# A change to a kernel

A Trainium2 kernel in raw Bass. Each change is traced through the code before it is run; then its result is given, and at the end why.

## The inputs

From the reference program:

~~~python
kernel_name = 'mk_vit_tower_d4_tok_img1024_r4_b042b9'
~~~

The reference program's inputs, by name, type and shape:

~~~text
x: float32 [16, 3, 112, 112]
L0_tok_W1: float32 [768, 256]
L0_tok_b1: float32 [256]
L0_tok_W2: float32 [256, 256]
L0_tok_b2: float32 [256]
L0_attn_Wq: float32 [512, 256]
L0_attn_Wkv_down: float32 [64, 256]
L0_attn_Wk_up: float32 [512, 64]
L0_attn_Wv_up: float32 [512, 64]
L0_attn_Wo: float32 [256, 512]
L0_ffn_Wg: float32 [256, 8]
L0_ffn_Ws1: float32 [256, 512]
L0_ffn_Ws3: float32 [256, 512]
L0_ffn_Ws2: float32 [512, 256]
L0_ffn_We1: float32 [8, 256, 512]
L0_ffn_We3: float32 [8, 256, 512]
L0_ffn_We2: float32 [8, 512, 256]
L1_attn_W1_q: float32 [64, 256]
L1_attn_W2_q: float32 [64, 256]
L1_attn_W1_k: float32 [64, 256]
L1_attn_W2_k: float32 [64, 256]
L1_attn_W_v: float32 [256, 256]
L1_attn_b_v: float32 [256]
L1_attn_W_out: float32 [256, 256]
L1_attn_b_out: float32 [256]
L1_ffn_w1: float32 [1024, 256]
L1_ffn_b1: float32 [1024]
L1_ffn_w2: float32 [256, 1024]
L1_ffn_b2: float32 [256]
L2_attn_Wq: float32 [256, 256]
L2_attn_bq: float32 [256]
L2_attn_Wk: float32 [256, 256]
L2_attn_bk: float32 [256]
L2_attn_Wv: float32 [256, 256]
L2_attn_bv: float32 [256]
L2_attn_Wo: float32 [256, 256]
L2_attn_bo: float32 [256]
L2_attn_conv_w: float32 [16, 16, 3]
L2_attn_conv_b: float32 [16]
L2_ffn_q_proj_w: float32 [128, 256]
L2_ffn_router_w: float32 [48, 128]
L2_ffn_aux_keys: float32 [1024, 128]
L2_ffn_aux_values: float32 [1024, 256]
L2_ffn_reliability_mask: float32 [1024]
L2_ffn_unc_w1: float32 [64, 256]
L2_ffn_unc_b1: float32 [64]
L2_ffn_unc_w2: float32 [1, 64]
L2_ffn_unc_b2: float32 [1]
L2_ffn_gate_w1: float32 []
L2_ffn_gate_bias: float32 []
L3_attn_Wq: float32 [256, 256]
L3_attn_Wk: float32 [256, 256]
L3_attn_Wv: float32 [256, 256]
L3_attn_Wo: float32 [256, 256]
L3_ffn_W_r: float32 [256, 256]
L3_ffn_W_k: float32 [256, 256]
L3_ffn_W_v: float32 [256, 256]
L3_ffn_mu_r: float32 [256]
L3_ffn_mu_k: float32 [256]
~~~

## The kernel

This version passes the check below. Parts that the changes do not touch are left out, as marked.

~~~python
from contextlib import ExitStack
from itertools import zip_longest
import numpy as np
import concourse.bass as bass
from concourse import mybir
ALU = mybir.AluOpType
ACT = mybir.ActivationFunctionType
AX = mybir.AxisListType
F32 = mybir.dt.float32
F16 = mybir.dt.float16
F8 = mybir.dt.float8e4
BF = mybir.dt.bfloat16
U32 = mybir.dt.uint32
P = 128
IMAGES = 16
# ... lines 16 to 18 left out
TILES = IMAGES // PAIR
LANES = 2
STEPS = TILES // LANES
VALID = PAIR * TOK
D = 256
DC = D // P
PATCH = 768
PC = PATCH // P
HEADS = 16
HD = D // HEADS
HPC = P // HD
# ... lines 30 to 37 left out
FF = 512
FFC = FF // P
EXPERTS = 8
BRANCHES = EXPERTS + 1
HALF = IMAGES * TOK // 2
UNITS = FFC * 2
EXPERT_WORDS = 2 * DC * FF + FFC * D
GRAIN = P
SIDES = P // GRAIN
SLOT_TILES = (2 * IMAGES * TOK + EXPERTS * (GRAIN - 1)) // GRAIN * GRAIN // P
GRAINS = SLOT_TILES * SIDES
# ... lines 49 to 54 stand in the diff
QC = QFF // P
KWIN = 8
KOUT = 6
BLOCKS = 9
KPAD = KOUT * BLOCKS + 2
# ... lines 60 to 70 left out
def tile_of(i, lane):
    return i * LANES + lane
def spread(ap, axis, n):
    out = ap.unsqueeze(axis)
    shape = list(out.shape)
    shape[axis] = n
    return out.broadcast_to(shape)
# ... lines 78 to 87 left out
class Chain:
    def __init__(self, eng, own):
        self.eng, self.own = eng, own
    def add(self, ins):
        self.own.n += 1
        ins.then_inc(self.own.sem, 1)
        return self.own.n
    def wait(self, n):
        self.eng.wait_ge(self.own.sem, n)
    def link(self, ins):
        self.wait(self.add(ins))
def lanes(i):
    return range(LANES) if i is not None else ()
# ... lines 101 to 103 left out
def rounds(eng, steps, before):
    through(zip_longest(before, steps(0, None)))
    for i in range(STEPS - 1):
        through(steps(i + 1, i))
    return steps(None, STEPS - 1)
def build(nc, a, out):
    with ExitStack() as ctx:
        def sb(name, shape, dt=F32):
            return ctx.enter_context(nc.sbuf_tensor(name, shape, dt))
        def sem(name):
            return ctx.enter_context(nc.semaphore(name))
        ps = ctx.enter_context(nc.psum_tensor("ps", [P, 8, 512], F32))
        def bank(lane, k):
            return ps[:, 4 * lane + k, :]
        def banks(lane, k, n):
            return ps[:, 4 * lane + k:4 * lane + k + n, :]
        class Carver:
            def __init__(self, base, size, dt=F32):
                self.base, self.size, self.dt, self.at = base, size, dt, 0
            def take(self, shape, dt=F32):
                n = int(np.prod(shape[1:]))
                words = n * mybir.dt.size(dt) // 4
                assert self.at + words <= self.size, (self.at, words, self.size)
                v = self.base[0:shape[0], self.at:self.at + words]
                self.at += words
                if dt != self.dt:
                    v = v.bitcast(dt)
                if len(shape) > 2:
                    names = [f"d{k}" for k in range(len(shape) - 1)]
                    v = v.rearrange(f"p ({' '.join(names)}) -> p {' '.join(names)}",
                                    **{k: s for k, s in zip(names, shape[1:])})
                return v
        experts = sb("experts", [P, EXPERTS * EXPERT_WORDS])
        common = sb("common", [P, EXPERT_WORDS])
        early_words = Carver(experts, EXPERTS * EXPERT_WORDS)
        early_words.at = (EXPERTS - 2) * EXPERT_WORDS
        common_words = Carver(common, EXPERT_WORDS)
        late = Carver(experts, EXPERTS * EXPERT_WORDS)
        homes = {"tokens": early_words, "tokens_out": early_words, "big": early_words, "lines": common_words,
                 "quant": late, "conv": late, "memory": late, "rope": late, "mix": late}
        LATE = ("quant", "conv", "memory", "rope", "mix")
        loads = {}
        def load(group, name, view=None, shape=None, dt=F32):
            src = a[name] if view is None else view
            shape = shape or list(src.shape)
            t = homes[group].take(shape, dt) if group in homes else sb("w_" + name, shape, dt)
            loads.setdefault(group, []).append((t, src))
            return t
# ... lines 152 to 159 left out
        ident = load("gate", "ident")
# ... lines 161 to 165 left out
        wg = load("gate", "gate", chunked("gate"))
        ramp = load("gate", "ramp")
        off_grid = load("gate", "off_grid")
        below = load("gate", "below")
        spill = load("gate", "spill")
        grains = load("gate", "grains")
        earlier_rows = load("gate", "earlier_rows")
        wl = load("lines", "line_w", chunked("line_w"))
        wv1 = load("lines", "line_v", chunked("line_v"))
# ... lines 175 to 183 stand in the diff
        qb2 = load("quant", "q_b2", rows("q_b2"))
        cwq = load("conv", "conv_wq", chunked("conv_wq"))
        cbq = load("conv", "conv_bq")
        cwk = load("conv", "conv_wk", chunked("conv_wk"))
        cbk = load("conv", "conv_bk")
# ... lines 189 to 192 left out
        taps = late.take([P, HEADS, 3])
# ... lines 194 to 202 left out
        rkT = late.take([RDP + 1, SLOTS])
# ... lines 204 to 221 left out
        h = sb("h", [P, TILES, D])
        stat = sb("stat", [P, LANES, nc.vector.BN_STATS_DIM])
        meanvar = sb("meanvar", [P, LANES, 2])
        rstd = sb("rstd", [P, LANES, 2])
        half_power = sb("half_power", [P, 1])
        eps = sb("eps", [P, 1])
        one = sb("one", [P, 1])
        spare = sb("spare", [P, LANES])
        credit = sb("credit", [P, 1])
        spare_late = sb("spare_late", [P, LANES])
        spare_act = sb("spare_act", [P, LANES])
        xn = sb("xn", [P, LANES, D])
        xT = sb("xT", [P, LANES, DC, P])
        vbd = sb("vbd", [P, LANES, PAIR, HPAIRS, 2, VW])
        smax = sb("smax", [P, LANES, HEADS])
        rden = sb("rden", [P, LANES, HEADS])
        on = sb("on", [P, LANES, BIG_D])
        oT = sb("oT", [P, LANES, BIG_C, P])
        y = sb("y", [P, LANES, D])
        padded_words = 3300
        padded = sb("padded", [P, padded_words])
        arena_words = 13600
        arena = sb("arena", [P, arena_words])
        x_slots = nc.dram_tensor("x_slots", [SPILL + 2 * TILES * (P - VALID), D], F32)
        y_slots = nc.dram_tensor("y_slots", [SPILL, D], F32)
        cut = Carver(padded, padded_words)
# ... lines 248 to 273 left out
        room_sems = {"room": sem("room")}
        ROOMS = ("big", "lines", "quant", "conv", "memory", "rope", "mix")
        early, late_part = Own(sem("dve_early")), Own(sem("dve_late"))
        own_pool = Own(sem("pool_own"))
        def all_read(dve, room, steps=STEPS):
            dve.wait_ge(room["room"], room.base + LANES * steps + LANES)
        def norm_stats(dve, s, chain, i, src=h, into=None):
            into = meanvar if into is None else into
            for l in range(LANES):
                n = chain.add(nc.vector.bn_stats(stat[:, l], src[:, tile_of(i, l)] if src is h else src[:, l]))
            chain.wait(n)
            nc.vector.memset(spare[:], 0.0)
            for l in range(LANES):
                nc.vector.bn_aggr(into[:, l], stat[:, l]).then_inc(s["stats"], 1)
        def norm_power(pool, s, i, lane):
            pool.wait_ge(s["stats"], s.done(i, lane))
            nc.gpsimd.tensor_tensor(rstd[:, lane, 0:1], meanvar[:, lane, 1:2], eps[:, 0:1],
                                    ALU.add).then_inc(s["veps"], 1)
            pool.wait_ge(s["veps"], s.done(i, lane))
            nc.gpsimd.tensor_tensor(rstd[:, lane, 1:2], rstd[:, lane, 0:1], half_power[:, 0:1],
                                    ALU.pow).then_inc(s["rstd"], 1)
        def norm_apply(dve, s, i, lane, into=None):
            dve.wait_ge(s["rstd"], s.done(i, lane))
            nc.vector.tensor_scalar(xn[:, lane] if into is None else into[:, tile_of(i, lane)], h[:, tile_of(i, lane)], meanvar[:, lane, 0:1],
                                    rstd[:, lane, 1:2], ALU.subtract, ALU.mult).then_inc(s["xn"], 1)
        def norm_start(dve, s, chain, nxt, into=None):
            if nxt == 0:
                norm_stats(dve, s, chain, nxt)
                for l in range(LANES):
                    norm_apply(dve, s, nxt, l, into)
            if nxt is not None and nxt + 1 < STEPS:
                norm_stats(dve, s, chain, nxt + 1)
        def norm_finish(dve, s, nxt, into=None):
# ... lines 307 to 311 left out
        def norm_powers(pool, s, i):
            for n in ((0, 1) if i == 0 else (i + 1,)):
                if n < STEPS:
                    for l in range(LANES):
                        norm_power(pool, s, n, l)
# ... lines 317 to 390 left out
        def project_out(pe, s, w, i, lane):
# ... lines 392 to 395 left out
            mm.then_inc(s["y_psum"], 1)
        def residual(dve, s, room, chain, bias, i, lane):
            dve.wait_ge(s["y_psum"], s.done(i, lane))
            n = tile_of(i, lane)
            src = bank(lane, 2)[:, 0:D]
            if bias is not None:
                chain.link(nc.vector.tensor_tensor(y[:, lane], src, bias[:], ALU.add))
                src = y[:, lane]
            nc.vector.tensor_tensor(h[:, n], h[:, n], src, ALU.add).then_inc(room["room"], 1)
        def load_group(sp, g):
            for t, src in loads[g]:
                sp.dma_start(t[:], src).then_inc(loaded[g], 16)
# ... lines 408 to 410 left out
        def load_expert(sp, into, x, signal):
            n = 2 * DC * FF
            sp.dma_start(into[:, 0:n], a["moe_up"][x].rearrange("p s c f -> p (s c f)")).then_inc(signal, 16)
            sp.dma_start(into[:, n:EXPERT_WORDS], a["moe_down"][x].rearrange("p f d -> p (f d)")).then_inc(signal, 16)
        def tokens_stage():
# ... lines 416 to 418 left out
            u_psum, hid_ready, y_psum = sem("tok_u"), sem("tok_hid"), sem("tok_y")
            y_room = sem("tok_y_room")
            def sync(sp):
                load_group(sp, "tokens")
                sp.dma_start(patches[:, 0:LANES], a["patches"][:, 0:LANES]).then_inc(first_in, 16)
                load_group(sp, "tokens_out")
                sp.dma_start(patches[:, LANES:TILES], a["patches"][:, LANES:TILES]).then_inc(patches_in, 16)
                for g in ("gate", "big"):
                    load_group(sp, g)
                sp.wait_ge(zeroed, 5)
# ... lines 429 to 433 left out
            def tensor(pe, before):
                need(pe, "tokens")
                def step(i):
# ... lines 437 to 447 left out
                    for l in range(LANES):
# ... lines 449 to 453 left out
                        mm.then_inc(y_psum, 1)
# ... lines 455 to 470 left out
            def vector(dve, before):
                need(dve, "tokens_out")
                with dve.Fori(0, STEPS) as i:
                    for l in range(LANES):
                        dve.wait_ge(y_psum, done(i, l))
# ... lines 476 to 480 left out
                nc.gpsimd.memset(credit[:], 0.0).then_inc(room_sems["room"], LANES)
            return dict(sync=sync, tensor=tensor, scalar=scalar, vector=vector, gpsimd=gpsimd)
        def big_stage():
# ... lines 484 to 498 left out
            def tensor(pe, before):
# ... lines 500 to 516 left out
                def steps(nxt, cur):
# ... lines 518 to 583 left out
                    for l in lanes(cur):
# ... lines 585 to 588 left out
                        mm.then_inc(e["y_psum"], 1)
# ... lines 590 to 630 left out
            def vector(dve, before):
# ... lines 632 to 637 left out
                ones.wait(early.n)
                first, second = Chain(dve, early), Chain(dve, late_part)
                def steps(nxt, cur):
                    if nxt is None:
                        all_read(dve, room, steps=STEPS - 1)
                    norm_start(dve, s, first, nxt)
                    yield
                    for l in lanes(cur):
# ... lines 646 to 648 left out
                        second.link(nc.vector.tensor_reduce(mx, sc, AX.X, ALU.max))
                        nc.vector.tensor_tensor(probs[:, l, :, 0:TOK].rearrange("p (m g) k -> p g m k", g=2), sc,
                                                spread(mx, 3, TOK), ALU.subtract).then_inc(e["shifted"], 1)
# ... lines 652 to 657 left out
                    for l in lanes(cur):
# ... lines 659 to 662 left out
                        second.link(nc.vector.reciprocal(rd, o[:, :, :, RANK]))
                        nc.vector.tensor_tensor(on[:, l].rearrange("p (m g d) -> p g m d", g=2, m=4),
                                                o[:, :, :, 0:RANK], spread(rd, 3, RANK), ALU.mult
# ... lines 666 to 673 left out
                    for l in lanes(cur):
                        dve.wait_ge(e["y_psum"], done(cur, l))
                        nc.vector.tensor_tensor(h[:, tile_of(cur, l)], h[:, tile_of(cur, l)],
                                                bank(l, 3)[:, 0:D], ALU.add).then_inc(room["room"], 1)
                    if nxt is None:
                        all_read(dve, room)
                return rounds(dve, steps, before)
            def gpsimd(pool):
# ... lines 682 to 687 stand in the diff
            xT_all = cut.take([P, TILES, DC, P])
            gated = cut.take([P, 2, HALF])
            gates = cut.take([P, TILES, EXPERTS])
            top = cut.take([P, TILES, 8])
            index = cut.take([P, TILES, 8], U32)
            place = cut.take([P, 2, TILES])
            chosen = cut.take([P, 2, TILES, EXPERTS])
            both = cut.take([P, TILES + 1, EXPERTS], BF)
            earlier16 = cut.take([P, P], BF)
            ones16 = cut.take([P, P], BF)
            left = cut.take([P, EXPERTS])
            filled = cut.take([P, EXPERTS, MOST])
            sizes = cut.take([P, EXPERTS])
            before_it = cut.take([P, EXPERTS, EXPERTS])
            begin = cut.take([P, EXPERTS])
            end = cut.take([P, EXPERTS])
            base = cut.take([P, TILES, EXPERTS])
            picked = cut.take([P, 2, TILES, EXPERTS])
            slot = cut.take([P, 2, TILES])
            slot_in = cut.take([P, 2, TILES], U32)
            slot_out = cut.take([P, 2, TILES], U32)
            passed = cut.take([1, GRAINS, EXPERTS])
            owner = cut.take([1, GRAINS])
            owner_index = cut.take([1, GRAINS], U32)
            total = cut.take([P, TILES])
            share = cut.take([P, 2, TILES])
            assert cut.at <= TILES * PC * P
# ... lines 715 to 723 stand in the diff
            s = Shared(norm_sems, NORMS.index("experts"))
            e = {k: sem("moe_" + k) for k in (
                "logit_psum", "gates", "tables", "both", "rank", "slots", "owner",
# ... lines 727 to 732 stand in the diff
                with eng.Fori(0, STEPS - 1) as i:
                    through(front(i + 1, i))
            def in_half(ap, half):
                n = TILES // 2
                v = ap[:, half * n:(half + 1) * n].rearrange("p t (b s) -> p t b s", b=PAIR)
                return v[:, :, :, 0:TOK]
            def sync(sp):
                sp.wait_ge(room_sems["room"], TILES + LANES)
                for x in range(EXPERTS - 2, EXPERTS):
                    load_expert(sp, expert(x), x, expert_in)
                def fetch(i):
                    if i >= AHEAD:
                        sp.wait_ge(e["xg_psum"], i - AHEAD + 1)
                    sp.dma_start(xg[:, i % AHEAD], x_slots[i * P:(i + 1) * P]).then_inc(xg_in[i % AHEAD], 16)
# ... lines 747 to 758 stand in the diff
            def tensor(pe, before):
                need(pe, "gate")
                def front(i, last):
                    yield
                    for l in range(LANES):
# ... lines 764 to 766 left out
                    for l in range(LANES):
                        pe.wait_ge(s["xT"], s.done(i, l))
                        if last is not None:
                            pe.wait_ge(e["gates"], done(last, l))
                        for c in range(DC):
                            mm = pe.matmul(bank(l, 1)[:, 0:EXPERTS], xT_all[:, tile_of(i, l), c], wg[:, c],
                                           start=(c == 0), stop=(c == DC - 1))
                        mm.then_inc(e["logit_psum"], 1)
                through(zip_longest(before, front(0, None)))
                for i in range(1, STEPS):
# ... lines 777 to 782 stand in the diff
                        pe.wait_ge(e["made"], unit - 1)
                    for side in range(2):
                        for c in range(DC):
                            at = (side * DC + c) * FF + f * P
# ... lines 787 to 808 stand in the diff
                owners = {}
                def half_of(g):
# ... lines 811 to 819 stand in the diff
                    mm.then_inc(e["xg_psum"], 1)
                def up(i):
                    for g in range(SIDES):
# ... lines 823 to 832 stand in the diff
                            for g in range(SIDES):
                                mm = pe.matmul(ps[half_of(g), 4 + 2 * (i % 2) + side, 0:FF], xgT[:, i % 2, c, half_of(g)],
                                               by_expert[:, owners[i * SIDES + g], at:at + FF],
                                               start=(c == 0), stop=(c == DC - 1))
# ... lines 837 to 851 stand in the diff
                            mm = pe.matmul(ps[half_of(g), 1, 0:D], madeT[:, i % 2, f, half_of(g)],
                                           by_expert[:, owners[i * SIDES + g], at:at + D],
                                           start=(f == 0), stop=(f == FFC - 1))
                    mm.then_inc(e["y_psum"], 1)
                turn(0)
                for i in range(SLOT_TILES + 2):
                    if i < SLOT_TILES:
                        up(i)
                    if 1 <= i <= SLOT_TILES:
                        turn_made(i - 1)
                    if i + 1 < SLOT_TILES:
# ... lines 863 to 868 stand in the diff
                    for l in range(LANES):
                        act.wait_ge(s["xT_psum"], s.done(i, l))
                        nc.scalar.copy(xT_all[:, tile_of(i, l)], bank(l, 0)[:, 0:D].rearrange("p (c t) -> p c t", c=DC)
                                       ).then_inc(s["xT"], 1)
                    yield
                    yield
                    for l in range(LANES):
                        act.wait_ge(e["logit_psum"], done(i, l))
                        nc.scalar.activation(gates[:, tile_of(i, l)], bank(l, 1)[:, 0:EXPERTS], ACT.Sigmoid
                                             ).then_inc(e["gates"], 1)
                opening(act, front, before)
                for unit in range(UNITS):
                    act.wait_ge(e["up"], unit + 1)
                    nc.scalar.activation(gated[:, unit % 2], ps[:, 4 + 2 * (unit % 2), 0:HALF], ACT.Silu
                                         ).then_inc(e["silu"], 1)
                def keep(i):
                    act.wait_ge(e["xg_psum"], i + 1)
                    nc.scalar.copy(xgT[:, i % 2], ps[:, 0, 0:D].rearrange("p (c t) -> p c t", c=DC)).then_inc(e["xgT"], 1)
                keep(0)
                for i in range(SLOT_TILES + 1):
                    if i < SLOT_TILES:
                        act.wait_ge(e["up"], UNITS + i + 1)
                        nc.scalar.activation(made[:, i % 2], ps[:, 4 + 2 * (i % 2)], ACT.Silu).then_inc(e["silu"], 1)
                    if i >= 1:
                        act.wait_ge(e["madeT_psum"], i)
                        nc.scalar.copy(madeT[:, (i - 1) % 2], ps[:, 2 + (i - 1) % 2].rearrange("p (f t) -> p f t", f=FFC)
                                       ).then_inc(e["madeT"], 1)
                    if i + 1 < SLOT_TILES:
                        keep(i + 1)
            def vector(dve, before):
                need(dve, "gate")
                first, second = Chain(dve, early), Chain(dve, late_part)
                def steps(nxt, cur):
                    norm_start(dve, s, first, nxt, kept)
                    yield
                    yield
                    for l in lanes(cur):
                        dve.wait_ge(e["gates"], done(cur, l))
                        second.add(nc.vector.max(top[:, tile_of(cur, l)], gates[:, tile_of(cur, l)]))
                    if cur is not None:
                        second.wait(late_part.n)
                    for l in lanes(cur):
                        n = tile_of(cur, l)
                        last = second.add(nc.vector.max_index(index[:, n], top[:, n], gates[:, n]))
                    if nxt is None:
                        second.wait(last)
# ... lines 915 to 919 left out
                chain.link(nc.vector.tensor_tensor(chosen, spread(spread(ramp[:], 1, TILES), 1, 2),
                                                   spread(place, 3, EXPERTS), ALU.is_equal))
                dve.wait_ge(e["tables"], 3)
                nc.vector.tensor_tensor(both[:, 0:TILES], chosen[:, 0], chosen[:, 1], ALU.add).then_inc(e["both"], 1)
                chain.link(nc.vector.tensor_tensor(total, top[:, :, 0], top[:, :, 1], ALU.add))
                chain.link(nc.vector.reciprocal(total, total))
                chain.link(nc.vector.tensor_scalar(total, total, 1.0 / 3.0, None, ALU.mult))
                chain.add(nc.vector.tensor_tensor(share, top[:, :, 0:2].rearrange("p t k -> p k t"), spread(total, 1, 2),
                                                  ALU.mult))
                dve.wait_ge(e["tables"], 4)
                def gate_common(unit):
                    f, half = unit // 2, unit % 2
                    dve.wait_ge(e["silu"], unit + 1)
                    side = ps[:, 4 + 2 * (unit % 2) + 1, 0:HALF].rearrange("p (t b s) -> p t b s", b=PAIR, s=TOK)
# ... lines 934 to 941 stand in the diff
                                                   ALU.is_gt))
                chain.link(nc.vector.tensor_reduce(left, filled, AX.X, ALU.add))
                chain.link(nc.vector.tensor_scalar(sizes, left, float(GRAIN), None, ALU.mult))
                chain.link(nc.vector.tensor_tensor(before_it, spread(sizes, 1, EXPERTS), below[:], ALU.mult))
                chain.link(nc.vector.tensor_reduce(begin, before_it, AX.X, ALU.add))
                chain.link(nc.vector.tensor_tensor(base, ps[:, 2, 0:TILES * EXPERTS].rearrange("p (t x) -> p t x", x=EXPERTS),
                                                   spread(begin, 1, TILES), ALU.add))
                chain.link(nc.vector.tensor_tensor(picked, chosen, spread(base, 1, 2), ALU.mult))
                chain.link(nc.vector.tensor_reduce(slot, picked, AX.X, ALU.add))
                nc.vector.tensor_tensor(slot_in, slot, spill[:], ALU.add).then_inc(e["slots"], 1)
                nc.vector.tensor_copy(slot_out, slot).then_inc(e["slots"], 1)
                chain.link(nc.vector.tensor_tensor(end, begin, sizes, ALU.add))
                chain.link(nc.vector.tensor_tensor(passed, spread(grains[0:1], 2, EXPERTS), spread(end[0:1], 1, GRAINS),
# ... lines 955 to 966 stand in the diff
                        nc.vector.tensor_tensor(made[:, i % 2], made[:, i % 2], ps[:, 4 + 2 * (i % 2) + 1], ALU.mult
# ... lines 968 to 986 stand in the diff
                    norm_powers(pool, s, i)
                nc.gpsimd.tensor_copy(earlier16, earlier_rows[:]).then_inc(e["tables"], 1)
                nc.gpsimd.memset(ones16, 1.0).then_inc(e["tables"], 1)
                nc.gpsimd.memset(both[:, TILES], 0.0).then_inc(e["tables"], 1)
                pads = hidden.rearrange("p f t (b s) -> p (f t b) s", b=PAIR)[:, :, TOK:SLOT]
                nc.gpsimd.memset(pads, 0.0).then_inc(e["tables"], 1)
                pool.wait_ge(e["slots"], 2)
                pool.wait_ge(x_cleared, 16)
                for t in range(TILES):
                    for k in range(2):
                        nc.gpsimd.indirect_dma_start(x_slots[:], bass.IndirectOffsetOnAxis(ap=slot_in[:, k, t:t + 1], axis=0),
# ... lines 998 to 1008 stand in the diff
            cut = Carver(arena, arena_words)
            v = {
                "scores": cut.take([P, LANES, HEADS, KPAD]),
                "probs": cut.take([P, LANES, HEADS, SLOT]),
# ... lines 1013 to 1019 left out
        def lines_stage():
# ... lines 1021 to 1024 left out
            lines = cut.take([P, LANES, 2 * HEADS, LINES])
            squares = cut.take([P, LANES, 2 * HEADS, LINES])
            norms = cut.take([P, LANES, 2 * HEADS])
            s = Shared(norm_sems, NORMS.index("lines"))
            t = Shared(attention_sems, ATTENTIONS.index("lines"))
            room = Shared(room_sems, ROOMS.index("lines"))
            e = {k: sem("line_" + k) for k in ("qk_psum", "qk", "norm", "minors", "clamped", "scale", "lines",
# ... lines 1032 to 1035 left out
            def tensor(pe, before):
                need(pe, "lines")
                def steps(nxt, cur):
# ... lines 1039 to 1072 left out
                    for l in lanes(nxt):
                        pe.wait_ge(e["lines"], done(nxt, l))
                        for g in range(2):
                            mm = pe.transpose(bank(l, 1)[0:LC, g * P:(g + 1) * P],
                                              lines[:, l, g * HEADS:(g + 1) * HEADS].rearrange("p h c -> p (h c)"),
# ... lines 1078 to 1083 left out
            def scalar(act, before):
                need(act, "lines")
# ... lines 1086 to 1112 left out
            def block_keys(eng, e, i, l, b, name):
                eng.wait_ge(e["kT"], done(i, l))
                keys = v["kT"][0:LC, l, 0, SLOT * b:SLOT * b + TOK]
                (nc.vector if name == "kbd_lo" else nc.gpsimd).tensor_tensor(
                    kbd(l)[:, b], spread(keys, 1, HEADS), spread(line_mask[:], 2, TOK),
                    ALU.mult).then_inc(e[name], 1)
            def vector(dve, before):
                need(dve, "lines")
                clear_probs(dve, probs)
                first, second = Chain(dve, early), Chain(dve, late_part)
# ... lines 1123 to 1129 stand in the diff
                        sc = scores[:, l, :, 0:TOK]
                        second.link(nc.vector.tensor_tensor(
                            sc.rearrange("p (g h) k -> p g h k", g=2),
                            banks(l, 2, 2)[:, :, 0:HPC * TOK].rearrange("p g (h k) -> p g h k", h=HPC),
                            spread(spread(causal[:], 1, HPC), 1, 2), ALU.add))
                        softmax_shift(dve, t, second, sc, probs[:, l, :, 0:TOK], cur, l)
                    yield
                    for l in lanes(nxt):
                        dve.wait_ge(e["minors"], done(nxt, l))
                        first.link(nc.vector.tensor_tensor(squares[:, l], lines[:, l], lines[:, l], ALU.mult))
                        nc.vector.tensor_reduce(norms[:, l], squares[:, l], AX.X, ALU.add).then_inc(e["norm"], 1)
                        dve.wait_ge(e["norm"], done(nxt, l))
                        first.link(nc.vector.tensor_scalar(norms[:, l], norms[:, l], 1e-24, None, ALU.max))
                        nc.vector.reciprocal(norms[:, l], norms[:, l]).then_inc(e["clamped"], 1)
                    yield
                    for l in lanes(cur):
                        normalise(dve, t, second, bv1, cur, l)
                    yield
                    for l in lanes(nxt):
                        dve.wait_ge(e["scale"], done(nxt, l))
                        first.add(nc.vector.tensor_tensor(squares[:, l, HEADS:], lines[:, l, HEADS:, ::-1],
                                                          spread(norms[:, l, HEADS:], 2, LINES), ALU.mult))
                        first.link(nc.vector.tensor_tensor(lines[:, l, 0:HEADS], lines[:, l, 0:HEADS],
                                                           spread(norms[:, l, 0:HEADS], 2, LINES), ALU.mult))
                        nc.vector.tensor_copy(lines[:, l, HEADS:], squares[:, l, HEADS:]).then_inc(e["lines"], 1)
# ... lines 1155 to 1171 stand in the diff
                        chain.link(nc.gpsimd.tensor_tensor(outer[:, l], spread(p[:, 0], 3, 4), spread(p[:, 1], 2, 4),
                                                           ALU.mult))
                        o = outer[:, l]
                        at = 0
                        for r in range(3):
                            ins = nc.gpsimd.tensor_tensor(lines[:, l, :, at:at + 3 - r], o[:, :, r, r + 1:4],
                                                          o[:, :, r + 1:4, r], ALU.subtract)
                            at += 3 - r
# ... lines 1180 to 1187 stand in the diff
            w8 = cut.take([P, QC, D], F8)
            b16 = cut.take([P, D], F16)
            y16 = cut.take([P, LANES, D], F16)
            s = Shared(norm_sems, NORMS.index("quant"))
            room = Shared(room_sems, ROOMS.index("quant"))
            e = {k: sem("quant_" + k) for k in ("up_lo", "up_hi", "h_lo", "h_hi", "w8", "y_psum")}
            QH = QC // 2
            def tensor(pe, before):
                need(pe, "quant")
                def steps(nxt, cur):
# ... lines 1198 to 1213 left out
                    for l in lanes(cur):
# ... lines 1215 to 1220 left out
                        mm.then_inc(e["y_psum"], 1)
# ... lines 1222 to 1237 left out
            def vector(dve, before):
                need(dve, "quant")
                first, second = Chain(dve, early), Chain(dve, late_part)
                def steps(nxt, cur):
                    if nxt is None:
                        all_read(dve, room, steps=STEPS - 1)
                    if nxt == 0:
                        norm_stats(dve, s, first, nxt)
                    else:
                        norm_start(dve, s, first, nxt)
# ... lines 1248 to 1255 left out
                    if cur is None:
                        yield
                        yield
                    if nxt == 0:
                        for l in lanes(nxt):
                            norm_apply(dve, s, nxt, l)
# ... lines 1262 to 1276 left out
                    for l in lanes(cur):
                        dve.wait_ge(e["w8"], 2)
                        dve.wait_ge(e["y_psum"], done(cur, l))
# ... lines 1280 to 1289 left out
        def conv_stage():
# ... lines 1291 to 1388 left out
            def block_keys(eng, i, l, c, name):
                eng.wait_ge(e["kpad"], done(i, l))
                (nc.vector if name == "kbd_lo" else nc.gpsimd).tensor_tensor(
                    kbd(l, c), spread(kpad[:, l, c], 3, HPC), spread(spread(head_mask[:], 1, KPAD), 1, PAIR),
                    ALU.mult).then_inc(e[name], 1)
            def vector(dve, before):
# ... lines 1395 to 1400 left out
                chain.wait(n)
                chain.link(nc.vector.tensor_tensor(mix[:, 0], mix[:, 0], mix[:, 1], ALU.add))
                nc.vector.tensor_tensor(mix[:, 0], mix[:, 0], mix[:, 2], ALU.add).then_inc(e["band"], 1)
                first, second = Chain(dve, early), Chain(dve, late_part)
                def steps(nxt, cur):
# ... lines 1406 to 1409 left out
                    for l in lanes(cur):
# ... lines 1411 to 1417 left out
                        second.wait(n)
# ... lines 1419 to 1455 left out
        def memory_stage():
# ... lines 1457 to 1464 left out
            gate = cut.take([P, TILES])
# ... lines 1466 to 1536 left out
            def scalar(act, before):
# ... lines 1538 to 1564 left out
                nc.scalar.activation(gate, flat(logvar), ACT.Sigmoid, scale=scalars[:, 1:2], bias=scalars[:, 2:3]
                                     ).then_inc(e["gate"], 1)
            def vector(dve, before):
                need(dve, "memory")
                first, second = Chain(dve, early), Chain(dve, late_part)
                def steps(nxt, cur):
# ... lines 1571 to 1577 left out
                    for l in lanes(cur):
# ... lines 1579 to 1582 left out
                        second.wait(n)
# ... lines 1584 to 1613 left out
                    if nxt is not None:
                        first.wait(n)
# ... lines 1616 to 1618 left out
                    if nxt is not None:
                        first.wait(n)
# ... lines 1621 to 1626 left out
                    for l in lanes(cur):
                        dve.wait_ge(e["found_psum"], done(cur, l))
                        second.link(nc.vector.reciprocal(total[:, l:l + 1], total[:, l:l + 1]))
                        nc.vector.tensor_scalar(found[:, tile_of(cur, l)], bank(l, 2)[:, 0:D], total[:, l:l + 1], None,
                                                ALU.mult).then_inc(room["room"], 1)
# ... lines 1632 to 1649 left out
                dve.wait_ge(e["gate"], 1)
# ... lines 1651 to 1654 left out
                chain.wait(early.n)
# ... lines 1656 to 1663 left out
        def rope_stage():
# ... lines 1665 to 1745 left out
            def block_keys(eng, i, l, c, name):
                eng.wait_ge(e["kT"], done(i, l))
                (nc.vector if name == "kbd_lo" else nc.gpsimd).tensor_tensor(
                    kbd(l, c), spread(images(v["kT"][:, l, c]), 2, HPC),
                    spread(spread(head_mask[:], 2, TOK), 1, PAIR), ALU.mult).then_inc(e[name], 1)
            def vector(dve, before):
                need(dve, "rope")
                clear_probs(dve, probs)
                first, second = Chain(dve, early), Chain(dve, late_part)
# ... lines 1755 to 1799 left out
        def mix_stage():
# ... lines 1801 to 1818 left out
            def sync(sp):
                with sp.Fori(0, STEPS) as i:
                    for l in range(LANES):
                        for b in range(PAIR):
                            sp.wait_ge(e["h"], done(i, l))
                            sp.dma_start(out[i * (LANES * PAIR) + (PAIR * l + b)],
                                         h[SLOT * b:SLOT * b + TOK, tile_of(i, l)]).then_inc(stored, 16)
                sp.wait_ge(stored, 16 * IMAGES)
# ... lines 1827 to 1871 left out
            def vector(dve, before):
# ... lines 1873 to 1876 left out
                first = Chain(dve, early)
# ... lines 1878 to 1941 left out
def lay_out(x):
# ... lines 1943 to 1956 left out
    up = np.stack([np.concatenate([t["L0_ffn_We1"], t["L0_ffn_Ws1"][None]]),
# ... lines 1958 to 1960 left out
    causal = np.zeros((P, TOK), f)
# ... lines 1962 to 1969 left out
    line_mask = np.zeros((LC, HEADS), f)
    for r in range(LC):
        line_mask[r, r // LINES] = signs[r % LINES]
    head_mask = (np.arange(P)[:, None] // HD == np.arange(HPC)[None]).astype(f)
# ... lines 1974 to 2036 left out
~~~

## The check

Each version is built for the chip and then run in the instruction-level simulator with its race detector on. The run must end, and the outputs must be finite and agree with the reference within bounds. A version can fail by a data race, a semaphore race, a deadlock, NaN or inf, wrong values, a read of memory that it has not written, or a refusal by the build. The simulator fills memory that was never written with NaN and refuses most reads of bytes that still belong to an earlier tile.

## Change 1, to the kernel above

~~~diff
--- before.py
+++ after.py
@@ -49,6 +49,7 @@
 MOST = -(-IMAGES * TOK // GRAIN)
 SPILL = GRAINS * GRAIN
 AHEAD = 4
+EARLY = 3
 LINES = 6
 LC = HEADS * LINES
 QFF = 1024
@@ -175,9 +176,9 @@
         bv1 = load("lines", "line_bv", rows("line_bv"))
         wo1 = load("lines", "line_o", chunked("line_o"))
         bo1 = load("lines", "line_bo", rows("line_bo"))
-        causal = load("lines", "causal")
-        line_mask = load("lines", "line_mask")
-        head_mask = load("lines", "head_mask")
+        causal = load("gate", "causal")
+        line_mask = load("gate", "line_mask")
+        head_mask = load("gate", "head_mask")
         qw1 = load("quant", "q_w1", chunked("q_w1"))
         qb1 = load("quant", "q_b1")
         qw2 = load("quant", "q_w2", chunked("q_w2"))
@@ -682,6 +683,7 @@
                 for i in range(STEPS):
                     norm_powers(pool, s, i)
             return dict(tensor=tensor, scalar=scalar, vector=vector, gpsimd=gpsimd)
+        routed = {}
         def experts_stage():
             cut = Carver(arena, arena_words)
             kept = cut.take([P, TILES, D])
@@ -715,9 +717,7 @@
             cut.at = TILES * PC * P
             hidden = cut.take([P, FFC, TILES, P])
             xg = cut.take([P, AHEAD, D])
-            over = Carver(arena, arena_words)
-            over.at = TILES * PC * P
-            back = over.take([P, 2, TILES, D])
+            back = Carver(arena, arena_words).take([P, 2, TILES, D])
             xgT = xT
             made = on
             madeT = oT
@@ -727,6 +727,7 @@
                 "sent", "xg_psum", "xgT", "up", "silu", "made", "madeT_psum", "madeT", "y_psum", "y")}
             xg_in = [sem(f"moe_xg_in{k}") for k in range(AHEAD)]
             y_out = [sem(f"moe_y_out{k}") for k in range(LANES)]
+            free = (1, 2, 3, 4, 5, 6, 7, 0)
             got = [sem(f"moe_got{i}") for i in range(STEPS)]
             def opening(eng, front, before):
                 through(zip_longest(before, front(0, None)))
@@ -747,12 +748,12 @@
                 sp.wait_ge(e["sent"], 16 * 2 * TILES)
                 for i in range(AHEAD - 1):
                     fetch(i)
-                sp.wait_ge(e["y_psum"], TILES)
+                sp.wait_ge(e["up"], UNITS)
                 load_group(sp, "lines")
                 for i in range(SLOT_TILES):
                     if i + AHEAD - 1 < SLOT_TILES:
                         fetch(i + AHEAD - 1)
-                    sp.wait_ge(e["y"], TILES + i + 1)
+                    sp.wait_ge(e["y"], EARLY + i + 1)
                     sp.dma_start(y_slots[i * P:(i + 1) * P], y[:, i % LANES]).then_inc(y_out[i % LANES], 16)
                 for g in LATE:
                     load_group(sp, g)
@@ -777,6 +778,14 @@
                     through(front(i, i - 1))
                 pe.wait_ge(common_in, 32)
                 pe.wait_ge(e["gates"], TILES)
+                pe.wait_ge(e["tables"], 3)
+                pe.wait_ge(e["both"], 1)
+                n = (TILES + 1) * EXPERTS
+                pe.matmul(ps[:, 2, 0:n], earlier16, both.rearrange("p t x -> p (t x)"), start=True, stop=False)
+                for t in range(TILES):
+                    mm = pe.matmul(ps[:, 2, (t + 1) * EXPERTS:n].rearrange("p (t x) -> p t x", x=EXPERTS),
+                                   ones16, spread(both[:, t], 1, TILES - t), start=False, stop=(t == TILES - 1))
+                mm.then_inc(e["rank"], 1)
                 for unit in range(UNITS):
                     f, half = unit // 2, unit % 2
                     if unit >= 2:
@@ -787,22 +796,15 @@
                             mm = pe.matmul(ps[:, 4 + 2 * (unit % 2) + side, 0:HALF], common[:, at:at + P],
                                            in_half(xT_all[:, :, c], half), start=(c == 0), stop=(c == DC - 1))
                     mm.then_inc(e["up"], 1)
-                    if unit == 1:
-                        pe.wait_ge(e["tables"], 3)
-                        pe.wait_ge(e["both"], 1)
-                        n = (TILES + 1) * EXPERTS
-                        pe.matmul(ps[:, 2, 0:n], earlier16, both.rearrange("p t x -> p (t x)"), start=True, stop=False)
-                        for t in range(TILES):
-                            mm = pe.matmul(ps[:, 2, (t + 1) * EXPERTS:n].rearrange("p (t x) -> p t x", x=EXPERTS),
-                                           ones16, spread(both[:, t], 1, TILES - t), start=False, stop=(t == TILES - 1))
-                        mm.then_inc(e["rank"], 1)
-                for t in range(TILES):
-                    pe.wait_ge(e["made"], UNITS)
+                def common_down(t):
                     for f in range(FFC):
                         at = 2 * DC * FF + f * D
-                        mm = pe.matmul(ps[:, t, 0:D], hidden[:, f, t], common[:, at:at + D],
+                        mm = pe.matmul(ps[:, free[t], 0:D], hidden[:, f, t], common[:, at:at + D],
                                        start=(f == 0), stop=(f == FFC - 1))
                     mm.then_inc(e["y_psum"], 1)
+                pe.wait_ge(e["made"], UNITS)
+                for t in range(EARLY):
+                    common_down(t)
                 pe.wait_ge(e["owner"], 1)
                 pe.wait_ge(expert_in, 32 * EXPERTS)
                 by_expert = experts[:].rearrange("p (x w) -> p x w", x=EXPERTS)
@@ -811,9 +813,7 @@
                     return slice(g * GRAIN, (g + 1) * GRAIN)
                 def turn(i):
                     pe.wait_ge(xg_in[i % AHEAD], 16 * (i // AHEAD + 1))
-                    if i == 0:
-                        pe.wait_ge(e["y"], 1)
-                    else:
+                    if i > 0:
                         pe.wait_ge(e["xgT"], i)
                     for c in range(DC):
                         mm = pe.transpose(ps[:, 0, c * P:(c + 1) * P], xg[:, i % AHEAD, c * P:(c + 1) * P], ident[:])
@@ -823,10 +823,7 @@
                         n = i * SIDES + g
                         owners[n] = pe.value_load(owner_index[0:1, n:n + 1], min_val=0, max_val=EXPERTS - 1)
                     pe.wait_ge(e["xgT"], i + 1)
-                    if i < 2:
-                        pe.wait_ge(e["y"], TILES)
-                    else:
-                        pe.wait_ge(e["made"], UNITS + i - 1)
+                    pe.wait_ge(e["made"], UNITS + i - 1)
                     for side in range(2):
                         for c in range(DC):
                             at = (side * DC + c) * FF
@@ -837,15 +834,16 @@
                     mm.then_inc(e["up"], 1)
                 def turn_made(i):
                     pe.wait_ge(e["made"], UNITS + i + 1)
-                    if i >= 2:
+                    if i < 2:
+                        pe.wait_ge(e["y"], EARLY)
+                    else:
                         pe.wait_ge(e["madeT"], i - 1)
                     for f in range(FFC):
                         mm = pe.transpose(ps[:, 2 + i % 2, f * P:(f + 1) * P], made[:, i % 2, f * P:(f + 1) * P], ident[:])
                     mm.then_inc(e["madeT_psum"], 1)
                 def down(i):
                     pe.wait_ge(e["madeT"], i + 1)
-                    if i >= 1:
-                        pe.wait_ge(e["y"], TILES + i)
+                    pe.wait_ge(e["y"], EARLY + i)
                     for f in range(FFC):
                         at = 2 * DC * FF + f * D
                         for g in range(SIDES):
@@ -863,6 +861,8 @@
                         turn(i + 1)
                     if i >= 2:
                         down(i - 2)
+                for t in range(EARLY, TILES):
+                    common_down(t)
             def scalar(act, before):
                 need(act, "gate")
                 def front(i, last):
@@ -934,8 +934,6 @@
                     nc.vector.tensor_tensor(in_half(hidden[:, f], half),
                                             gated[:, unit % 2].rearrange("p (t b s) -> p t b s", b=PAIR, s=TOK),
                                             side, ALU.mult).then_inc(e["made"], 1)
-                gate_common(0)
-                gate_common(1)
                 dve.wait_ge(e["rank"], 1)
                 counts = ps[:, 2, TILES * EXPERTS:(TILES + 1) * EXPERTS]
                 chain.link(nc.vector.tensor_tensor(filled, spread(counts, 2, MOST), spread(grains[:, 0:MOST], 1, EXPERTS),
@@ -955,12 +953,14 @@
                                                    ALU.is_ge))
                 chain.link(nc.vector.tensor_reduce(owner, passed, AX.X, ALU.add))
                 nc.vector.tensor_scalar(owner_index, owner, float(EXPERTS - 1), None, ALU.min).then_inc(e["owner"], 1)
-                for unit in range(2, UNITS):
+                for unit in range(UNITS):
                     gate_common(unit)
-                for t in range(TILES):
-                    dve.wait_ge(e["y_psum"], t + 1)
-                    nc.vector.scalar_tensor_tensor(out=h[:, t], in0=ps[:, t, 0:D], scalar=1.0 / 3.0, in1=h[:, t],
+                def add_common(t, tiles):
+                    dve.wait_ge(e["y_psum"], tiles + t + 1)
+                    nc.vector.scalar_tensor_tensor(out=h[:, t], in0=ps[:, free[t], 0:D], scalar=1.0 / 3.0, in1=h[:, t],
                                                    op0=ALU.mult, op1=ALU.add).then_inc(e["y"], 1)
+                for t in range(EARLY):
+                    add_common(t, 0)
                 for i in range(SLOT_TILES + 2):
                     if i < SLOT_TILES:
                         dve.wait_ge(e["silu"], UNITS + i + 1)
@@ -968,19 +968,13 @@
                                                 ).then_inc(e["made"], 1)
                     if i >= 2:
                         n = i - 2
-                        dve.wait_ge(e["y_psum"], TILES + n + 1)
+                        dve.wait_ge(e["y_psum"], EARLY + n + 1)
                         if n >= LANES:
                             dve.wait_ge(y_out[n % LANES], 16 * (n // LANES))
                         nc.vector.tensor_copy(y[:, n % LANES], ps[:, 1, 0:D]).then_inc(e["y"], 1)
-                dve.wait_ge(e["y"], TILES)
-                for t in range(0, TILES, LANES):
-                    dve.wait_ge(got[t // LANES], 16 * 2 * LANES)
-                    for k in range(2):
-                        for l in range(LANES):
-                            n = chain.add(nc.vector.scalar_tensor_tensor(
-                                out=h[:, t + l], in0=back[:, k, t + l], scalar=share[:, k, t + l:t + l + 1],
-                                in1=h[:, t + l], op0=ALU.mult, op1=ALU.add))
-                        chain.wait(n)
+                for t in range(EARLY, TILES):
+                    add_common(t, SLOT_TILES)
+                dve.wait_ge(e["y"], SLOT_TILES + TILES)
             def gpsimd(pool):
                 need(pool, "gate")
                 for i in range(STEPS):
@@ -998,11 +992,23 @@
                                                      kept[:, t], None).then_inc(e["sent"], 16)
                 for k in range(LANES):
                     pool.wait_ge(y_out[k], 16 * SLOT_TILES // LANES)
-                for t in range(TILES):
+            def fetch_back(pool, i):
+                for l in range(LANES):
                     for k in range(2):
+                        t = tile_of(i, l)
                         nc.gpsimd.indirect_dma_start(back[:, k, t], None, y_slots[:],
                                                      bass.IndirectOffsetOnAxis(ap=slot_out[:, k, t:t + 1], axis=0)
-                                                     ).then_inc(got[t // LANES], 16)
+                                                     ).then_inc(got[i], 16)
+            def add_back(dve, chain, i):
+                dve.wait_ge(got[i], 16 * 2 * LANES)
+                for k in range(2):
+                    for l in range(LANES):
+                        t = tile_of(i, l)
+                        n = chain.add(nc.vector.scalar_tensor_tensor(
+                            out=h[:, t], in0=back[:, k, t], scalar=share[:, k, t:t + 1], in1=h[:, t],
+                            op0=ALU.mult, op1=ALU.add))
+                    chain.wait(n)
+            routed["fetch"], routed["add"] = fetch_back, add_back
             return dict(sync=sync, tensor=tensor, scalar=scalar, vector=vector, gpsimd=gpsimd)
         second_words = LANES * (HEADS * (KPAD + SLOT) + HPAIRS * P)
         def small_buffers():
@@ -1123,7 +1129,11 @@
                 def steps(nxt, cur):
                     if nxt is None:
                         all_read(dve, room, steps=STEPS - 1)
-                    norm_start(dve, s, first, nxt)
+                    if nxt == 0:
+                        routed["add"](dve, first, 0)
+                        norm_stats(dve, s, first, 0)
+                        for l in lanes(nxt):
+                            norm_apply(dve, s, nxt, l)
                     yield
                     for l in lanes(cur):
                         dve.wait_ge(t["scores"], t.done(cur, l))
@@ -1155,17 +1165,23 @@
                     for l in lanes(nxt):
                         block_keys(dve, e, nxt, l, 0, "kbd_lo")
                     yield
+                    if nxt is not None and nxt + 1 < STEPS:
+                        routed["add"](dve, first, nxt + 1)
+                        norm_stats(dve, s, first, nxt + 1)
+                    for l in lanes(cur):
+                        residual(dve, t, room, second, bo1, cur, l)
                     norm_finish(dve, s, nxt)
-                    for l in lanes(cur):
-                        residual(dve, t, room, second, bo1, cur, l)
                     if nxt is None:
                         all_read(dve, room)
                 return rounds(dve, steps, before)
             def gpsimd(pool):
                 need(pool, "lines")
                 chain = Chain(pool, own_pool)
+                routed["fetch"](pool, 0)
+                routed["fetch"](pool, 1)
+                for l in range(LANES):
+                    norm_power(pool, s, 0, l)
                 for i in range(STEPS):
-                    norm_powers(pool, s, i)
                     for l in range(LANES):
                         pool.wait_ge(e["qk"], done(i, l))
                         p = flat[:, l].rearrange("p (s h c) -> p s h c", s=2, c=4)
@@ -1180,8 +1196,15 @@
                             if r < 2:
                                 chain.add(ins)
                         ins.then_inc(e["minors"], 1)
+                    if i == 0:
+                        routed["fetch"](pool, 2)
                     for l in range(LANES):
                         block_keys(pool, e, i, l, 1, "kbd_hi")
+                    if i == 0:
+                        routed["fetch"](pool, 3)
+                    if i + 1 < STEPS:
+                        for l in range(LANES):
+                            norm_power(pool, s, i + 1, l)
             return dict(tensor=tensor, scalar=scalar, vector=vector, gpsimd=gpsimd)
         def quant_stage():
             cut = late
~~~

### Trace

**1. The diff in order.**
- `EARLY = 3` is added.
- `causal`, `line_mask` and `head_mask` move from group `lines` to `gate`.
- A dict `routed` is added.
- `back` moves from arena word 6144 to word 0.
- `free` maps common tiles to banks 1..7,0.
- Sync: `load_group(sp,"lines")` now waits `up`>=UNITS, and the y store waits `EARLY+i+1`.
- PE: the rank matmuls (bank 2) move ahead of the units. Common down is split into 3 early and 5 late tiles. The waits of `turn`, `up`, `turn_made` and `down` change.
- DVE: all `gate_common` calls follow the owner work, `add_common` is split, and the add of `back` leaves the stage.
- Pool: the fetch of `back` leaves the stage.
- Lines stage: DVE and Pool call `routed["add"]` and `routed["fetch"]`, and `norm_power` and `residual` are reordered.

**2. Group moves and `common`.** `lines` lives in `common_words`, and late `common_down` still reads words from `2*DC*FF` = 2048 on. Could the early load overwrite them? Only wl, wv1, bv1, wo1 and bo1 remain. With 256-column matrices and 256-word rows they take 512+512+256+512+256 = 2048 words, ending where the down weights begin. The width of `line_w` is not printed, but it would have to exceed 256 columns to cross. The up half 0..2047 is last read by unit 7, and `sp.wait_ge(e["up"], UNITS)` covers that. The three masks get small tiles of their own, loaded with `gate`.

**3. PE banks, opening.** Rank writes bank 2 after `both`>=1. DVE reads it into `filled` and `base` through `chain.link` before any `gate_common`. PE waits `made`>=8 before common tile 1 writes bank 2, so that is ordered. Nothing DVE needs for `both` depends on `up`, so there is no cycle.

**4. PE banks, the loop.**
- `turn(0)` writes bank 0, last read by the xT copies. PE waited on those before the logits.
- `up(0)` waits `made`>=7 for banks 4,5 (unit 6). `up(1)` waits 8 for banks 6,7 (unit 7). `up(2)` waits 9.
- `turn_made(0)` and `turn_made(1)` wait `y`>=3 for banks 2 and 3. `down(0)` waits `y`>=3 for bank 1, and `down(n)` waits 3+n.
- At the end, `turn_made(SLOT_TILES-1)` waited for every `made`, so banks 4..7 are free for tiles 3..6. Bank 0 for tile 7 was freed by the last `xgT`.

**5. Counts.** `y_psum` goes to 3, then 3+SLOT_TILES, then SLOT_TILES+8. `add_common(t, SLOT_TILES)` waits SLOT_TILES+t+1, matching the t+1 common tiles then finished. The sync store waits 3+i+1 = slot tile i copied. The final `y` wait equals SLOT_TILES+TILES. These agree.

**6. Can DVE and Pool deadlock in lines?** Pool fetches 0 and 1, then waits stats(0). DVE waits got[0], produces stats(0) and applies it. DVE then needs got[1] for stats(1). Pool runs minors(0), fetch 2, `kbd_hi`, fetch 3 and `norm_power(1)`. At step 1 DVE needs got[2], already issued. No cycle appears, and each `got[i]` receives 4×16 = 64, as waited.

**7. `back` at word 0: old contents.** `back` is 2·8·256 = 4096 words, 0..4095. It covers `kept` (0..2047) and `xT_all` (2048..4095). `pool.wait_ge(y_out[k], ...)` follows the expert tiles, which follow the scatters (`sent`) and the common ups. The old readers are finished.

**8. `back` at word 0: new neighbours.** `back` now stays live into the lines stage. `small_buffers` begins with `cut = Carver(arena, arena_words)`, then `"scores": cut.take([P, LANES, HEADS, KPAD])` and `"probs": cut.take([P, LANES, HEADS, SLOT])`. KPAD = 6·9+2 = 56, so scores is 2·16·56 = 1792 words, 0..1791. SLOT is 64 (two slots fill 128 partitions), so probs is 2048 words, 1792..3839. Both lie inside `back`. The lines that bind `scores` and `probs` in `lines_stage` are left out. The stage uses those names together with `v["kT"]`, so this reading is likely but not printed.

**9. First access under that reading.** `clear_probs(dve, probs)` runs at the start of the lines vector code, after `dve.wait_ge(e["y"], SLOT_TILES + TILES)`. Pool meanwhile waits only for `need(pool, "lines")` and `y_out`, then issues `routed["fetch"](pool, 0)`. That writes `back[:,0,0:2]` at words 0..511 and `back[:,1,0:2]` at 2048..2559, the latter inside probs. Does anything order the clear with the DMA? `y_out` completes from stores needing `y` of 3+SLOT_TILES at most, not DVE's later clear, and DVE first waits `got[0]` after the clear. A write-write race follows if the pad columns are what is cleared.

**10. Later trips.** In `steps(1, 0)` DVE writes `scores` for cur=0 near the top, but `routed["add"](dve, first, 2)` comes at the end of that step and reads words 1024..1535. Fetch 2 was issued on Pool after minors(0), with no wait on or by the scores write. The DMA and the scores write are unordered, and the values would be lost too. Fetch 3 and its add in `steps(2, 1)` repeat this.

**11. `slot_out` and `share`.** Both remain in the arena below word 6144 (`assert cut.at <= TILES * PC * P`) and above `gated` at 4096. They are now read during lines: `slot_out` by fetches 0..3, `share` by adds up to `steps(2,1)`. Formerly both were dead before lines began. `second_words` = 2·(16·120+HPAIRS·128) suggests buffers of lines extend past probs, into them. The layout is left out, so this only adds weight.

**12. Weighing.** The expert schedule, the counts and the `common` reuse hold. The arena placement does not: `back` shares words with `scores` and `probs` while fetched and added in the very stage that uses them. The first clash expected is the `clear_probs` write against the first gather, then scores against fetch 2. Wrong values would follow only if the detector stayed silent. The doubt is the left-out binding of `scores` and `probs`. The forecast is a data race.

Verdict before the run: it fails with a data race (chance of passing: 30 in 100).

### Result

The version failed with a data race.

~~~text
RaceCondition: Single-core race (core 0)
WRITE(arena) without proper synchronization with prior op WRITE(arena) that updates moe_got0 to 32, but this WRITE only waited on moe_got0 >= 0. The prior op is SDMA packets on SWDGE queue 0 (qPoolDynamic) engines 0,1,2,3,4,5,6,7,8,9,10,11,12,13,14,15 (#17 on engine 0).
Prior Instruction I-422 :  PL DMACopy out=[dt.float32@arena_set+2048:[[13600, 128], [1, 256]]] in=[dt.float32@y_slots_set:[[256, 2560], [1, 256]], dt.uint32@arena_set+5764:[[13600, 128], [1, 1]], R[Pool_last_index_420]] queue=qPoolDynamic mode=Copy oob_is_err=True cce_op=AluOpType.bypass single_packet=False ant_dge_precooked=False  update:S[moe_got0]+=16
Current Instruction I-6992 : DVE Memset wait:S[loaded_lines]>=80 out=[dt.float32@arena_set+1792:[[13600, 128], [1, 2048]]] mode=Const constant=0  update:S[dve_early]++1
~~~

## Trying a fix

Step 9 found it: current `I-6992` clears `probs` at 1792, length 2048; prior `I-422` gathers `back[:, 1, 0]` at 2048, and the clear waits for `moe_got0` 0, not 32. Steps 10 and 11 name the likely further clashes. `back`, `slot_out` and `share` need homes outside `arena`.

~~~diff
--- before.py
+++ after.py
@@ -708,15 +708,15 @@
             slot = cut.take([P, 2, TILES])
             slot_in = cut.take([P, 2, TILES], U32)
-            slot_out = cut.take([P, 2, TILES], U32)
+            slot_out = sb("routed_slots", [P, 2, TILES], U32)[:]
             passed = cut.take([1, GRAINS, EXPERTS])
             owner = cut.take([1, GRAINS])
             owner_index = cut.take([1, GRAINS], U32)
             total = cut.take([P, TILES])
-            share = cut.take([P, 2, TILES])
+            share = sb("routed_share", [P, 2, TILES])[:]
             assert cut.at <= TILES * PC * P
             cut.at = TILES * PC * P
             hidden = cut.take([P, FFC, TILES, P])
             xg = cut.take([P, AHEAD, D])
-            back = Carver(arena, arena_words).take([P, 2, TILES, D])
+            back = late.take([P, 2, TILES, D])
             xgT = xT
             made = on
~~~

`late` gives `back` 4096 words apart from its weights; `y_out` follows every expert matmul, so the gathers overwrite finished expert weights. `slot_out` and `share` are written while experts are live, hence their own small tiles. The risk is space: `late` has 24576 words, but its use is partly left out, and the two tiles need 128 bytes per partition more. A left-out reuse of `experts` is the other doubt. The printed counts agree, so passing is likelier than not. Chance of passing: 64 in 100.

The patched version passed the check.

The run confirms that the message is gone and nothing else shows in the simulator; the patched version was not run on a chip. The patch cures the overlap and keeps the delayed fetch and add. It gives up 4096 words of `late` and 128 bytes per partition for the tiles. That `slot_out` and `share` needed moving rested on left-out lines; no run tested those two lines alone.

## Why change 1 failed

Program order on two engines orders nothing between them: before a buffer's words are taken again, the later writer has to come, through a wait or a chain of waits, after the last use of what they held. The old code did so, waiting for every `got` and adding `back` before its expert stage ended. Change 1 moves the add past the clear of `probs`, so a wait on `moe_got0` before the clear would order the two writes and still zero rows not yet added. The Trainium skill's page "DMA: Bandwidth & Descriptors" gives the completion semaphore as the available ordering, so a chip could lose gathered rows or dirty `probs` (not run).

The trace in hindsight. The trace forecast the failure by its true cause; steps 8 and 9 decided it. Step 8 rested on the left-out binding of `scores` and `probs`, and step 9 on the unseen body of `clear_probs`; the message settles both for `probs`, showing one Memset from word 1792 over all 2048 words rather than only pad columns; it does not show `scores`. `loaded_lines>=80` confirms the five loads of step 2; the width of `line_w` stays unprinted. The clash of `scores` with fetch 2 (step 10) was not reported, and the patched version lacks it. Step 11 leaned on the unprinted HPAIRS; the message puts the index for k=1 at word 5764, and the patched version moves `slot_out` and `share` out of the arena.

To carry over. When a change delays a DMA and its consumer into the next stage, list the words of the destination, the index and the scale operands against every buffer the next stage carves from the same arena, its initial clears included.
